# A change to a kernel

A Trainium2 kernel in Tile for eight cores. Each change is traced through the code before it is run; then its result is given, and at the end why.

## The inputs

From the reference program:

~~~python
kernel_name = 'mk_adj_resnorm_d1_adj_512_d124f0'
_drawn_inputs = setup_float32
def setup_float32(seed: int = 0):
    np.random.seed(seed)
    _w = jnp.asarray
    def _rec_inputs():
        import jax
        import jax.numpy as jnp
        _gk = jax.random.key(0)
        x = -0.0005963 + 1.001 * jax.random.normal(jax.random.fold_in(_gk, 1), (3327, 512), jnp.float32)
        _w = (1.0 + jnp.arange(3327, dtype=jnp.float32)) ** -0.5
        _w = _w / _w.mean()
        _pij = jnp.clip(0.00480914 * _w[:, None] * _w[None, :], 0.0, 1.0)
        _a = jax.random.uniform(jax.random.fold_in(_gk, 2), (3327, 3327)) < _pij
        _af = _a.astype(jnp.float32)
        adj = _af
        return x, adj
    x, adj = _rec_inputs()
    def _L0_gnn_setup():
        import jax, jax.numpy as jnp
        import numpy as np
        N = 6144
        D_IN = 512
        D_OUT = 512
        DENSITY = 0.005
        key = jax.random.key(0)
        ks = jax.random.split(key, 12)
        x = jax.random.normal(ks[0], (N, D_IN), dtype=jnp.float32)
        adj_a = (jax.random.uniform(ks[1], (N, N)) < DENSITY).astype(jnp.float32)
        adj_b = (jax.random.uniform(ks[2], (N, N)) < DENSITY).astype(jnp.float32)
        W_sa = jax.random.normal(ks[3], (D_IN, D_OUT), dtype=jnp.float32) * (1.414 / np.sqrt(D_IN + D_OUT))
        a_sa = jax.random.normal(ks[4], (1, 2 * D_OUT), dtype=jnp.float32) * (1.414 / np.sqrt(1 + 2 * D_OUT))
        stdv = 1.0 / np.sqrt(D_OUT)
        W_gcnb = jax.random.uniform(ks[5], (D_IN, D_OUT), minval=-stdv, maxval=stdv, dtype=jnp.float32)
        b_gcnb = jax.random.uniform(ks[6], (D_OUT,), minval=-stdv, maxval=stdv, dtype=jnp.float32)
        s = 1.0 / np.sqrt(2 * D_IN)
        Wa = jax.random.uniform(ks[7], (1, 2 * D_IN), minval=-s, maxval=s, dtype=jnp.float32)
        ba = jax.random.uniform(ks[8], (1,), minval=-s, maxval=s, dtype=jnp.float32)
        Wb = jax.random.uniform(ks[9], (1, 2 * D_IN), minval=-s, maxval=s, dtype=jnp.float32)
        bb = jax.random.uniform(ks[10], (1,), minval=-s, maxval=s, dtype=jnp.float32)
        return {'x': x, 'adj_a': adj_a, 'adj_b': adj_b, 'W_sa': W_sa, 'a_sa': a_sa, 'W_gcnb': W_gcnb, 'b_gcnb': b_gcnb, 'Wa': Wa, 'ba': ba, 'Wb': Wb, 'bb': bb}
    _L0_gnn_all = _L0_gnn_setup()
    _L0_gnn_in = {k: v for k, v in _L0_gnn_all.items() if k in ('W_sa', 'a_sa', 'W_gcnb', 'b_gcnb', 'Wa', 'ba', 'Wb', 'bb', )}
    del _L0_gnn_all
    return {
        "x": x,
        "adj": adj,
        "L0_gnn_W_sa": _L0_gnn_in["W_sa"],
        "L0_gnn_a_sa": _L0_gnn_in["a_sa"],
        "L0_gnn_W_gcnb": _L0_gnn_in["W_gcnb"],
        "L0_gnn_b_gcnb": _L0_gnn_in["b_gcnb"],
        "L0_gnn_Wa": _L0_gnn_in["Wa"],
        "L0_gnn_ba": _L0_gnn_in["ba"],
        "L0_gnn_Wb": _L0_gnn_in["Wb"],
        "L0_gnn_bb": _L0_gnn_in["bb"],
    }
def setup_float32(seed=0):
    import zlib
    import numpy as np
    out = dict(_drawn_inputs(seed))
    spreads = {}
    factors = {'L0_gnn_a_sa': 3.283, 'L0_gnn_b_gcnb': 21.63, 'L0_gnn_Wa': 3.196}
    for name, (base, spread) in spreads.items():
        noise = np.random.default_rng([zlib.crc32(name.encode()), seed]).standard_normal(out[name].shape)
        drawn = base * np.exp(spread * noise) if base else spread * noise
        out[name] = jnp.asarray(drawn.astype(out[name].dtype))
    for name, factor in factors.items():
        out[name] = (out[name] * factor).astype(out[name].dtype)
    return out
def setup_inputs():
    return {k: jnp.asarray(v).astype(jnp.bfloat16) for k, v in setup_float32(0).items()}
~~~

## The kernel

This version passes the check below.

~~~python
from concourse import bass, mybir
from concourse.expressions import smax
N = 3327
D = 512
NB = 26
RI = 416
JG = 832
TILES = [(0, 128), (128, 128), (256, 96), (352, 64)]
XCH = [(0, 4), (4, 8), (8, 14), (14, 20), (20, 26)]
ACH = [(0, 8), (8, 16), (16, 26)]
F32 = mybir.dt.float32
BF = mybir.dt.bfloat16
U16 = mybir.dt.int16
AF = mybir.ActivationFunctionType
OP = mybir.AluOpType
def input_shard_spec():
    return {}
def kernel(tc, ins, outs):
    nc = tc.nc
    x, adj = ins["x"], ins["adj"]
    wsa, asa = ins["L0_gnn_W_sa"], ins["L0_gnn_a_sa"]
    wg, bg = ins["L0_gnn_W_gcnb"], ins["L0_gnn_b_gcnb"]
    Wa, ba, Wb, bb = ins["L0_gnn_Wa"], ins["L0_gnn_ba"], ins["L0_gnn_Wb"], ins["L0_gnn_bb"]
    out = outs[0]
    def jbase(a):
        return JG * a - (1 if a == 3 else 0)
    from contextlib import ExitStack
    with ExitStack() as es:
        big = es.enter_context(tc.sbuf_pool(name="big", bufs=1))
        wk = es.enter_context(tc.sbuf_pool(name="wk", bufs=2))
        sm = es.enter_context(tc.sbuf_pool(name="sm", bufs=1))
        ps_sl = es.enter_context(tc.psum_pool(name="ps_sl", bufs=1))
        ps_misc = es.enter_context(tc.psum_pool(name="ps_misc", bufs=1))
        ps_st = es.enter_context(tc.psum_pool(name="ps_st", bufs=2))
        ps_acc = es.enter_context(tc.psum_pool(name="ps_acc", bufs=1))
        xs = big.tile([128, NB, D], BF, name="xs")
        adjn = big.tile([128, 13, JG], BF, name="adjn")
        at = big.tile([128, NB, RI], BF, name="at")
        mk = big.tile([128, NB, RI], U16, name="mk")
        ex = big.tile([128, NB, RI], BF, name="ex")
        ws = big.tile([128, 4, D], BF, name="ws")
        wgs = big.tile([128, 4, D], BF, name="wgs")
        a_b = sm.tile([128, 2 * D], BF, name="a_b")
        bg_b = sm.tile([128, D], BF, name="bg_b")
        wrow = sm.tile([16, 128], BF, name="wrow")
        gbias = sm.tile([128, 2], BF, name="gbias")
        pid = nc.sync.partition_id()
        st = nc.sync.snap(smax(pid * RI - 1, 0), min_val=0, max_val=7 * RI - 1)
        def load_x(eng, c):
            b0, b1 = XCH[c]
            for a in range(4):
                r0 = jbase(a) + 32 * b0
                eng.dma_start(
                    out=xs[32 * a:32 * a + 32, b0:b1, :],
                    in_=x[r0:r0 + 32 * (b1 - b0), :].rearrange("(b c) d -> c b d", c=32))
        def load_adj(eng, c):
            b0, b1 = ACH[c]
            for a in range(4):
                c0 = jbase(a) + 32 * b0
                eng.dma_start(
                    out=adjn[32 * a:32 * a + 32, :, 32 * b0:32 * b1],
                    in_=adj[bass.ds(st, RI), c0:c0 + 32 * (b1 - b0)].rearrange("(g r) c -> r g c", r=32))
        load_x(nc.scalar, 0)
        load_adj(nc.sync, 0)
        load_x(nc.scalar, 1)
        nc.gpsimd.dma_start(out=a_b[:], in_=asa[0:1, :].partition_broadcast(128))
        nc.gpsimd.dma_start(out=ws[:], in_=wsa[:, :].rearrange("(t p) o -> p t o", p=128))
        load_adj(nc.sync, 1)
        xo = []
        for t, (i0, n) in enumerate(TILES):
            xt = sm.tile([128, D], BF, name=f"xo{t}")
            nc.sync.dma_start(out=xt[:n, :], in_=x[bass.ds(st + i0, n), :])
            xo.append(xt)
        load_x(nc.scalar, 2)
        load_adj(nc.sync, 2)
        load_x(nc.scalar, 3)
        load_x(nc.scalar, 4)
        nc.gpsimd.dma_start(out=wrow[0:8, :], in_=Wa[0, :].rearrange("(t p) -> t p", p=128))
        nc.gpsimd.dma_start(out=wrow[8:16, :], in_=Wb[0, :].rearrange("(t p) -> t p", p=128))
        nc.gpsimd.dma_start(out=gbias[:, 0:1], in_=ba[None, :].partition_broadcast(128))
        nc.gpsimd.dma_start(out=gbias[:, 1:2], in_=bb[None, :].partition_broadcast(128))
        nc.gpsimd.dma_start(out=bg_b[:], in_=bg[None, :].partition_broadcast(128))
        nc.gpsimd.dma_start(out=wgs[:], in_=wg[:, :].rearrange("(t p) o -> p t o", p=128))
        ident_f = sm.tile([128, 128], F32, name="ident_f")
        nc.gpsimd.memset(ident_f[:], 1.0)
        nc.gpsimd.affine_select(out=ident_f[:], in_=ident_f[:], compare_op=OP.is_equal, fill=0.0,
                                base=0, pattern=[[-1, 128]], channel_multiplier=1)
        ident = sm.tile([128, 128], BF, name="ident")
        nc.gpsimd.tensor_copy(ident[:], ident_f[:])
        ones_f = sm.tile([128, 128], F32, name="ones_f")
        nc.gpsimd.memset(ones_f[:], 1.0)
        acc = sm.tile([128, RI], F32, name="acc")
        mhalf = sm.tile([128, 1], F32, name="mhalf")
        nc.gpsimd.memset(mhalf[:], -0.5)
        def transpose_adj(c):
            b0, b1 = ACH[c]
            if c == 0:
                nc.vector.memset(adjn[96:128, :, 0:1], 0.0)
            for b in range(b0, b1, 2):
                nc.vector.transpose(
                    at[:, b:b + 2, :].rearrange("p b (g r) -> p g b r", r=32),
                    adjn[:, :, 32 * b:32 * b + 64].rearrange("p g (b r) -> p g b r", r=32))
        psA = [ps_acc.tile([128, D], F32, name=f"psA{dt}") for dt in range(4)]
        def mm_a(b):
            for dt in range(4):
                nc.tensor.matmul(psA[dt][:, :RI], xs[:, b, 128 * dt:128 * dt + 128], at[:, b, :],
                                 start=(b == 0), stop=(b == NB - 1))
        transpose_adj(0)
        junk = sm.tile([128, D], F32, name="junk")
        v1c = sm.tile([128, 4], F32, name="v1c")
        v2c = sm.tile([128, 4], F32, name="v2c")
        dg = sm.tile([128, 4, 128], F32, name="dg")
        v2b = sm.tile([128, D], F32, name="v2b")
        v1w = sm.tile([128, 4, 2, 128], BF, name="v1w")
        v1lo = sm.tile([128, 4], F32, name="v1lo")
        v1h = sm.tile([128, 4], BF, name="v1h")
        sr = sm.tile([128, NB], F32, name="sr")
        for dt in range(4):
            nc.vector.tensor_tensor_reduce(out=junk[:], in0=ws[:, dt, :], in1=a_b[:, D:2 * D], scale=1.0, scalar=0.0,
                                           op0=OP.mult, op1=OP.add, accum_out=v2c[:, dt:dt + 1])
        for dt in range(4):
            nc.gpsimd.tensor_scalar(dg[:, dt, :], ident_f[:], v2c[:, dt:dt + 1], None, OP.mult)
        pv = ps_misc.tile([128, D], F32, name="pm")
        for dt in range(4):
            nc.tensor.matmul(pv[:, 128 * dt:128 * dt + 128], ones_f[:], dg[:, dt, :], start=True, stop=True)
        nc.scalar.copy(v2b[:], pv[:])
        for dt in range(4):
            nc.vector.tensor_tensor_reduce(out=junk[:], in0=ws[:, dt, :], in1=a_b[:, 0:D], scale=1.0, scalar=0.0,
                                           op0=OP.mult, op1=OP.add, accum_out=v1c[:, dt:dt + 1])
        nc.vector.tensor_copy(v1h[:], v1c[:])
        nc.vector.tensor_tensor(v1lo[:], v1c[:], v1h[:], OP.subtract)
        for dt in range(4):
            nc.gpsimd.tensor_scalar(v1w[:, dt, 0, :], ones_f[:], v1c[:, dt:dt + 1], None, OP.mult)
            nc.gpsimd.tensor_scalar(v1w[:, dt, 1, :], ones_f[:], v1lo[:, dt:dt + 1], None, OP.mult)
        xT = sm.tile([128, 4, RI], BF, name="xT")
        for dt in range(4):
            pt = ps_misc.tile([128, 1024], BF, name="pm")
            for t, (i0, n) in enumerate(TILES):
                nc.tensor.transpose(pt[:, i0:i0 + n], xo[t][:n, 128 * dt:128 * dt + 128], ident[:n, :n])
            nc.scalar.copy(xT[:, dt, :], pt[:, :RI])
        wT = sm.tile([128, 16], BF, name="wT")
        pw = ps_misc.tile([128, 1024], BF, name="pm")
        nc.tensor.transpose(pw[:, :16], wrow[:, :], ident[:16, :16])
        nc.scalar.copy(wT[:], pw[:, :16])
        psl = ps_sl.tile([128, D], F32, name="psl")
        for k in range(8):
            nc.tensor.matmul(psl[:, :RI], v1w[:, k // 2, k % 2, :], xT[:, k // 2, :], start=(k == 0), stop=(k == 7))
        slb = sm.tile([128, RI], F32, name="slb")
        nc.scalar.mul(slb[:], psl[:, :RI], 0.99)
        wx = sm.tile([128, 4, 3], BF, name="wx")
        nc.vector.tensor_copy(wx[:, :, 0], wT[:, 4:8])
        nc.vector.tensor_copy(wx[:, :, 1], wT[:, 12:16])
        nc.vector.tensor_copy(wx[:, :, 2], v1c[:])
        sr01 = sm.tile([128, NB], F32, name="sr01")
        for c in range(1, len(ACH)):
            transpose_adj(c)
        for b in range(NB):
            mm_a(b)
        for b in range(NB):
            nc.vector.tensor_tensor_reduce(out=junk[:], in0=xs[:, b, :], in1=v2b[:], scale=1.0, scalar=0.0,
                                           op0=OP.mult, op1=OP.add, accum_out=sr[:, b:b + 1])
        nc.vector.tensor_scalar(sr01[:], sr[:], 0.01, None, OP.mult)
        def make_e(b0, nb, c0, c1):
            w = c1 - c0
            tmp = wk.tile([128, 2, RI], F32, name="tmp")
            for k in range(nb):
                nc.vector.tensor_scalar(tmp[:, k, :w], slb[:, c0:c1], sr[:, b0 + k:b0 + k + 1], sr01[:, b0 + k:b0 + k + 1], OP.add, OP.max)
            nc.scalar.activation(ex[:, b0:b0 + nb, c0:c1], tmp[:, :nb, :w], AF.Exp, scale=-1.0)
            nc.vector.tensor_scalar(mk[:, b0:b0 + nb, c0:c1], at[:, b0:b0 + nb, c0:c1], 0.0, -1.0, OP.not_equal, OP.mult)
            e16 = ex[:, b0:b0 + nb, c0:c1].bitcast(U16)
            nc.vector.tensor_tensor(e16, e16, mk[:, b0:b0 + nb, c0:c1], OP.bitwise_and)
            for k in range(nb):
                b = b0 + k
                if b == 0:
                    nc.gpsimd.tensor_copy(acc[:, c0:c1], ex[:, b, c0:c1])
                else:
                    nc.gpsimd.tensor_tensor(acc[:, c0:c1], acc[:, c0:c1], ex[:, b, c0:c1], OP.add)
        for b in range(0, NB, 2):
            make_e(b, 2, 0, 128)
        for b in range(0, NB, 2):
            make_e(b, 2, 128, RI)
        y2 = sm.tile([128, 4, RI], BF, name="y2")
        for dt in range(4):
            nc.scalar.copy(y2[:, dt, :], psA[dt][:, :RI])
        half = sm.tile([128, 2], F32, name="half")
        nc.vector.tensor_scalar(half[:], gbias[:], 0.5, None, OP.mult)
        gates, bts, dens = [], [], []
        for t, (i0, n) in enumerate(TILES):
            pb = ps_st.tile([128, D], F32, name="pst")
            for dt in range(4):
                nc.tensor.matmul(pb[:n, :], y2[:, dt, i0:i0 + n], wgs[:, dt, :], start=(dt == 0), stop=(dt == 3))
            pg = ps_misc.tile([128, D], F32, name="pm")
            for dt in range(4):
                nc.tensor.matmul(pg[:n, 0:3], xT[:, dt, i0:i0 + n], wx[:, dt, :], start=(dt == 0), stop=False, skip_group_check=True)
            for dt in range(4):
                nc.tensor.matmul(pg[:n, 0:2], y2[:, dt, i0:i0 + n], wT[:, dt:dt + 9:8], start=False, stop=(dt == 3), skip_group_check=True)
            g = sm.tile([128, 2], F32, name=f"g{t}")
            for q in range(2):
                nc.scalar.activation(g[:n, q:q + 1], pg[:n, q:q + 1], AF.Tanh, bias=half[:n, q:q + 1], scale=0.5)
            nc.vector.tensor_scalar(g[:n, :], g[:n, :], 0.5, 0.5, OP.mult, OP.add)
            bt = sm.tile([128, D], F32, name=f"bt{t}")
            nc.vector.tensor_tensor(bt[:n, :], pb[:n, :], bg_b[:n, :], OP.add)
            nc.gpsimd.tensor_scalar(bt[:n, :], bt[:n, :], g[:n, 1:2], None, OP.mult)
            ep = sm.tile([128, 1], F32, name=f"ep{t}")
            nc.scalar.activation(ep[:n, :], pg[:n, 2:3], AF.Exp, scale=0.01)
            nc.vector.tensor_scalar(ep[:n, :], ep[:n, :], 1e-5, None, OP.mult)
            dens.append(ep)
            gates.append(g)
            bts.append(bt)
        for t, (i0, n) in enumerate(TILES):
            pe = ps_acc.tile([128, 4, n], F32, name=f"psA{t}")
            for b in range(NB):
                for dt in range(4):
                    nc.tensor.matmul(pe[:, dt, :], xs[:, b, 128 * dt:128 * dt + 128], ex[:, b, i0:i0 + n],
                                     start=(b == 0 and dt == 0), stop=(b == NB - 1), skip_group_check=True)
            pd = ps_misc.tile([128, D], F32, name="pm")
            nc.tensor.matmul(pd[:n, 0:1], acc[:, i0:i0 + n], ones_f[:, 0:1], start=True, stop=True)
            sa = sm.tile([128, 1], F32, name=f"sa{t}")
            nc.vector.tensor_tensor(sa[:n, :], pd[:n, 0:1], dens[t][:n, :], OP.add)
            nc.vector.reciprocal(sa[:n, :], sa[:n, :])
            nc.vector.tensor_tensor(sa[:n, :], sa[:n, :], gates[t][:n, 0:1], OP.mult)
            y1 = wk.tile([128, 4, 128], BF, name="y1")
            nc.vector.tensor_copy(y1[:, 0:2, :n], pe[:, 0:2, :])
            nc.scalar.copy(y1[:, 2:4, :n], pe[:, 2:4, :])
            pz = ps_st.tile([128, D], F32, name="pst")
            for dt in range(4):
                nc.tensor.matmul(pz[:n, :], y1[:, dt, :n], ws[:, dt, :], start=(dt == 0), stop=(dt == 3))
            z = wk.tile([128, D], F32, name="z")
            nc.vector.scalar_tensor_tensor(z[:n, :], pz[:n, :], sa[:n, :], bts[t][:n, :], OP.mult, OP.add)
            nc.scalar.activation(z[:n, :], z[:n, :], AF.Tanh, scale=0.5)
            y = wk.tile([128, D], F32, name="y")
            nc.vector.scalar_tensor_tensor(y[:n, :], z[:n, :], 0.5, xo[t][:n, :], OP.mult, OP.add)
            stt = sm.tile([128, 6], F32, name=f"st{t}")
            nc.vector.bn_stats(stt[:n, :], y[:n, :])
            mv = sm.tile([128, 2], F32, name=f"mv{t}")
            nc.vector.bn_aggr(mv[:n, :], stt[:n, :])
            rs = sm.tile([128, 1], F32, name=f"rs{t}")
            nc.vector.tensor_scalar(rs[:n, :], mv[:n, 1:2], 1e-5, None, OP.add)
            nc.gpsimd.tensor_tensor(rs[:n, :], rs[:n, :], mhalf[:n, :], OP.pow)
            res = sm.tile([n, D], BF, name=f"res{t}")
            nc.vector.tensor_scalar(res[:, :], y[:n, :], mv[:n, 0:1], rs[:n, :], OP.subtract, OP.mult)
            every = sm.tile([n, 8, D], BF, name=f"every{t}")
            with tc.collective(replica_groups=[list(range(8))], shared_outs=[every[:]], sems=1) as cc:
                (recv,) = cc.sems
                inc = cc.remote_dma_broadcast_einops(every[:], res[:], remote_sem=recv, repeat="R p f -> S p R f")
                cc.wait_inc(recv, inc, acquire=[every[:]])
            nc.sync.dma_start(out=out[i0:i0 + n, :], in_=every[:, 0, :])
            nc.scalar.dma_start(out=out[RI - 1:N, :].rearrange("(r q) d -> q r d", r=7)[i0:i0 + n],
                                in_=every[:, 1:8, :])
~~~

## The check

Each version is built for the chip and then run in the instruction-level simulator with its race detector on. The run must end, and the outputs must be finite and agree with the reference within bounds. A version can fail by a data race, a semaphore race, a deadlock, NaN or inf, wrong values, a read of memory that it has not written, or a refusal by the build. The simulator fills memory that was never written with NaN and refuses most reads of bytes that still belong to an earlier tile. Tile gives a tile its slot at its first write; tiles of one tag take their slots in the order in which the code first writes them, while other ready work may be reordered; a deadlock over slots is found when the kernel is built.

## Change 1, to the kernel above

~~~diff
--- before.py
+++ after.py
@@ -1,5 +1,6 @@
+from contextlib import ExitStack
 from concourse import bass, mybir
-from concourse.expressions import smax
+from concourse.expressions import smax, smin
 N = 3327
 D = 512
 NB = 26
@@ -10,12 +11,16 @@
 ACH = [(0, 8), (8, 16), (16, 26)]
 F32 = mybir.dt.float32
 BF = mybir.dt.bfloat16
-U16 = mybir.dt.int16
+I16 = mybir.dt.int16
 AF = mybir.ActivationFunctionType
 OP = mybir.AluOpType
+ET = mybir.EngineType
 def input_shard_spec():
     return {}
 def kernel(tc, ins, outs):
+    with ExitStack() as es:
+        body(tc, ins, outs, es)
+def body(tc, ins, outs, es):
     nc = tc.nc
     x, adj = ins["x"], ins["adj"]
     wsa, asa = ins["L0_gnn_W_sa"], ins["L0_gnn_a_sa"]
@@ -23,227 +28,257 @@
     Wa, ba, Wb, bb = ins["L0_gnn_Wa"], ins["L0_gnn_ba"], ins["L0_gnn_Wb"], ins["L0_gnn_bb"]
     out = outs[0]
     def jbase(a):
-        return JG * a - (1 if a == 3 else 0)
-    from contextlib import ExitStack
-    with ExitStack() as es:
-        big = es.enter_context(tc.sbuf_pool(name="big", bufs=1))
-        wk = es.enter_context(tc.sbuf_pool(name="wk", bufs=2))
-        sm = es.enter_context(tc.sbuf_pool(name="sm", bufs=1))
-        ps_sl = es.enter_context(tc.psum_pool(name="ps_sl", bufs=1))
-        ps_misc = es.enter_context(tc.psum_pool(name="ps_misc", bufs=1))
-        ps_st = es.enter_context(tc.psum_pool(name="ps_st", bufs=2))
-        ps_acc = es.enter_context(tc.psum_pool(name="ps_acc", bufs=1))
-        xs = big.tile([128, NB, D], BF, name="xs")
-        adjn = big.tile([128, 13, JG], BF, name="adjn")
-        at = big.tile([128, NB, RI], BF, name="at")
-        mk = big.tile([128, NB, RI], U16, name="mk")
-        ex = big.tile([128, NB, RI], BF, name="ex")
-        ws = big.tile([128, 4, D], BF, name="ws")
-        wgs = big.tile([128, 4, D], BF, name="wgs")
-        a_b = sm.tile([128, 2 * D], BF, name="a_b")
-        bg_b = sm.tile([128, D], BF, name="bg_b")
-        wrow = sm.tile([16, 128], BF, name="wrow")
-        gbias = sm.tile([128, 2], BF, name="gbias")
-        pid = nc.sync.partition_id()
-        st = nc.sync.snap(smax(pid * RI - 1, 0), min_val=0, max_val=7 * RI - 1)
-        def load_x(eng, c):
-            b0, b1 = XCH[c]
-            for a in range(4):
-                r0 = jbase(a) + 32 * b0
-                eng.dma_start(
-                    out=xs[32 * a:32 * a + 32, b0:b1, :],
-                    in_=x[r0:r0 + 32 * (b1 - b0), :].rearrange("(b c) d -> c b d", c=32))
-        def load_adj(eng, c):
-            b0, b1 = ACH[c]
-            for a in range(4):
-                c0 = jbase(a) + 32 * b0
-                eng.dma_start(
-                    out=adjn[32 * a:32 * a + 32, :, 32 * b0:32 * b1],
-                    in_=adj[bass.ds(st, RI), c0:c0 + 32 * (b1 - b0)].rearrange("(g r) c -> r g c", r=32))
-        load_x(nc.scalar, 0)
-        load_adj(nc.sync, 0)
-        load_x(nc.scalar, 1)
-        nc.gpsimd.dma_start(out=a_b[:], in_=asa[0:1, :].partition_broadcast(128))
-        nc.gpsimd.dma_start(out=ws[:], in_=wsa[:, :].rearrange("(t p) o -> p t o", p=128))
-        load_adj(nc.sync, 1)
-        xo = []
-        for t, (i0, n) in enumerate(TILES):
-            xt = sm.tile([128, D], BF, name=f"xo{t}")
-            nc.sync.dma_start(out=xt[:n, :], in_=x[bass.ds(st + i0, n), :])
-            xo.append(xt)
-        load_x(nc.scalar, 2)
-        load_adj(nc.sync, 2)
-        load_x(nc.scalar, 3)
-        load_x(nc.scalar, 4)
-        nc.gpsimd.dma_start(out=wrow[0:8, :], in_=Wa[0, :].rearrange("(t p) -> t p", p=128))
-        nc.gpsimd.dma_start(out=wrow[8:16, :], in_=Wb[0, :].rearrange("(t p) -> t p", p=128))
-        nc.gpsimd.dma_start(out=gbias[:, 0:1], in_=ba[None, :].partition_broadcast(128))
-        nc.gpsimd.dma_start(out=gbias[:, 1:2], in_=bb[None, :].partition_broadcast(128))
-        nc.gpsimd.dma_start(out=bg_b[:], in_=bg[None, :].partition_broadcast(128))
-        nc.gpsimd.dma_start(out=wgs[:], in_=wg[:, :].rearrange("(t p) o -> p t o", p=128))
-        ident_f = sm.tile([128, 128], F32, name="ident_f")
-        nc.gpsimd.memset(ident_f[:], 1.0)
-        nc.gpsimd.affine_select(out=ident_f[:], in_=ident_f[:], compare_op=OP.is_equal, fill=0.0,
-                                base=0, pattern=[[-1, 128]], channel_multiplier=1)
-        ident = sm.tile([128, 128], BF, name="ident")
-        nc.gpsimd.tensor_copy(ident[:], ident_f[:])
-        ones_f = sm.tile([128, 128], F32, name="ones_f")
-        nc.gpsimd.memset(ones_f[:], 1.0)
-        acc = sm.tile([128, RI], F32, name="acc")
-        mhalf = sm.tile([128, 1], F32, name="mhalf")
-        nc.gpsimd.memset(mhalf[:], -0.5)
-        def transpose_adj(c):
-            b0, b1 = ACH[c]
-            if c == 0:
-                nc.vector.memset(adjn[96:128, :, 0:1], 0.0)
-            for b in range(b0, b1, 2):
-                nc.vector.transpose(
-                    at[:, b:b + 2, :].rearrange("p b (g r) -> p g b r", r=32),
-                    adjn[:, :, 32 * b:32 * b + 64].rearrange("p g (b r) -> p g b r", r=32))
-        psA = [ps_acc.tile([128, D], F32, name=f"psA{dt}") for dt in range(4)]
-        def mm_a(b):
+        return JG * a - (1 if a >= 1 else 0)
+    big = es.enter_context(tc.sbuf_pool(name="big", bufs=1))
+    wk = es.enter_context(tc.sbuf_pool(name="wk", bufs=2))
+    sm = es.enter_context(tc.sbuf_pool(name="sm", bufs=1))
+    ps_misc = es.enter_context(tc.psum_pool(name="ps_misc", bufs=2))
+    ps_st = es.enter_context(tc.psum_pool(name="ps_st", bufs=2))
+    ps_acc = es.enter_context(tc.psum_pool(name="ps_acc", bufs=1))
+    es.enter_context(tc.manual_schedule(engines={ET.PE, ET.DVE, ET.Activation, ET.Pool, ET.SP}))
+    xs = big.tile([128, NB, D], BF, name="xs")
+    adjn = big.tile([128, 13, JG], BF, name="adjn")
+    at = big.tile([128, NB, RI], BF, name="at")
+    ex = big.tile([128, NB, RI], BF, name="ex")
+    ws = big.tile([128, 4, D], BF, name="ws")
+    wgs = big.tile([128, 4, D], BF, name="wgs")
+    bg_b = sm.tile([128, D], BF, name="bg_b")
+    wrow = sm.tile([24, 128], BF, name="wrow")
+    gbias = sm.tile([128, 2], BF, name="gbias")
+    ident_f = sm.tile([128, 128], F32, name="ident_f")
+    ident = sm.tile([128, 128], BF, name="ident")
+    ones_f = sm.tile([128, 1], F32, name="ones_f")
+    acc = sm.tile([128, RI], F32, name="acc")
+    mhalf = sm.tile([128, 1], F32, name="mhalf")
+    nc.gpsimd.memset(ident_f[:], 1.0)
+    nc.gpsimd.affine_select(out=ident_f[:], in_=ident_f[:], compare_op=OP.is_equal, fill=0.0,
+                            base=0, pattern=[[-1, 128]], channel_multiplier=1)
+    nc.vector.tensor_copy(ident[:], ident_f[:])
+    nc.gpsimd.memset(ones_f[:], 1.0)
+    nc.gpsimd.memset(mhalf[:], -0.5)
+    nc.scalar.dma_start(out=ws[:], in_=wsa[:, :].rearrange("(t p) o -> p t o", p=128))
+    nc.scalar.dma_start(out=wrow[0:8, :], in_=asa[0, :].rearrange("(t p) -> t p", p=128))
+    nc.scalar.dma_start(out=wrow[8:16, :], in_=Wa[0, :].rearrange("(t p) -> t p", p=128))
+    nc.scalar.dma_start(out=wrow[16:24, :], in_=Wb[0, :].rearrange("(t p) -> t p", p=128))
+    def load_x(eng, c):
+        b0, b1 = XCH[c]
+        for a in range(4):
+            r0 = jbase(a) + 32 * b0
+            eng.dma_start(
+                out=xs[32 * a:32 * a + 32, b0:b1, :],
+                in_=x[r0:r0 + 32 * (b1 - b0), :].rearrange("(b c) d -> c b d", c=32))
+    def load_adj(eng, c):
+        b0, b1 = ACH[c]
+        for a in range(4):
+            c0 = jbase(a) + 32 * b0
+            eng.dma_start(
+                out=adjn[32 * a:32 * a + 32, :, 32 * b0:32 * b1],
+                in_=adj[bass.ds(st, RI), c0:c0 + 32 * (b1 - b0)].rearrange("(g r) c -> r g c", r=32))
+    load_x(nc.scalar, 0)
+    pid = nc.sync.partition_id()
+    st = nc.sync.snap(smax(smin(pid * RI - smin(pid >> 1, 1), 7 * RI - 1), 0), min_val=0, max_val=7 * RI - 1)
+    load_adj(nc.sync, 0)
+    xo = []
+    for t, (i0, n) in enumerate(TILES):
+        xt = sm.tile([128, D], BF, name=f"xo{t}")
+        nc.sync.dma_start(out=xt[:n, :], in_=x[bass.ds(st + i0, n), :])
+        xo.append(xt)
+    load_x(nc.sync, 1)
+    load_adj(nc.sync, 1)
+    load_x(nc.sync, 2)
+    load_adj(nc.sync, 2)
+    load_x(nc.sync, 3)
+    load_x(nc.sync, 4)
+    nc.sync.dma_start(out=wgs[:], in_=wg[:, :].rearrange("(t p) o -> p t o", p=128))
+    nc.sync.dma_start(out=gbias[:, 0:1], in_=ba[None, :].partition_broadcast(128))
+    nc.sync.dma_start(out=gbias[:, 1:2], in_=bb[None, :].partition_broadcast(128))
+    nc.sync.dma_start(out=bg_b[:], in_=bg[None, :].partition_broadcast(128))
+    aw = sm.tile([128, 24], BF, name="aw")
+    wtt = sm.tile([128, 4, D], BF, name="wtt")
+    pw = ps_misc.tile([128, 1024], BF, name="pm")
+    nc.tensor.transpose(pw[:, :24], wrow[:, :], ident[:24, :24])
+    nc.scalar.copy(aw[:], pw[:, :24])
+    for q in range(2):
+        pq = ps_st.tile([128, 2, D], BF, name="pst")
+        for k in range(2):
             for dt in range(4):
-                nc.tensor.matmul(psA[dt][:, :RI], xs[:, b, 128 * dt:128 * dt + 128], at[:, b, :],
-                                 start=(b == 0), stop=(b == NB - 1))
-        transpose_adj(0)
-        junk = sm.tile([128, D], F32, name="junk")
-        v1c = sm.tile([128, 4], F32, name="v1c")
-        v2c = sm.tile([128, 4], F32, name="v2c")
-        dg = sm.tile([128, 4, 128], F32, name="dg")
-        v2b = sm.tile([128, D], F32, name="v2b")
-        v1w = sm.tile([128, 4, 2, 128], BF, name="v1w")
-        v1lo = sm.tile([128, 4], F32, name="v1lo")
-        v1h = sm.tile([128, 4], BF, name="v1h")
-        sr = sm.tile([128, NB], F32, name="sr")
-        for dt in range(4):
-            nc.vector.tensor_tensor_reduce(out=junk[:], in0=ws[:, dt, :], in1=a_b[:, D:2 * D], scale=1.0, scalar=0.0,
-                                           op0=OP.mult, op1=OP.add, accum_out=v2c[:, dt:dt + 1])
-        for dt in range(4):
-            nc.gpsimd.tensor_scalar(dg[:, dt, :], ident_f[:], v2c[:, dt:dt + 1], None, OP.mult)
-        pv = ps_misc.tile([128, D], F32, name="pm")
-        for dt in range(4):
-            nc.tensor.matmul(pv[:, 128 * dt:128 * dt + 128], ones_f[:], dg[:, dt, :], start=True, stop=True)
-        nc.scalar.copy(v2b[:], pv[:])
-        for dt in range(4):
-            nc.vector.tensor_tensor_reduce(out=junk[:], in0=ws[:, dt, :], in1=a_b[:, 0:D], scale=1.0, scalar=0.0,
-                                           op0=OP.mult, op1=OP.add, accum_out=v1c[:, dt:dt + 1])
-        nc.vector.tensor_copy(v1h[:], v1c[:])
-        nc.vector.tensor_tensor(v1lo[:], v1c[:], v1h[:], OP.subtract)
-        for dt in range(4):
-            nc.gpsimd.tensor_scalar(v1w[:, dt, 0, :], ones_f[:], v1c[:, dt:dt + 1], None, OP.mult)
-            nc.gpsimd.tensor_scalar(v1w[:, dt, 1, :], ones_f[:], v1lo[:, dt:dt + 1], None, OP.mult)
-        xT = sm.tile([128, 4, RI], BF, name="xT")
-        for dt in range(4):
-            pt = ps_misc.tile([128, 1024], BF, name="pm")
+                ot = 2 * q + k
+                nc.tensor.transpose(pq[:, k, 128 * dt:128 * dt + 128], ws[:, dt, 128 * ot:128 * ot + 128], ident[:, :])
+        if q == 0:
+            nc.scalar.copy(wtt[:, 0:2, :], pq[:])
+        else:
+            nc.vector.tensor_copy(wtt[:, 2:4, :], pq[:])
+    pv = ps_misc.tile([128, 4, 2], F32, name="pm")
+    for dt in range(4):
+        for ot in range(4):
+            nc.tensor.matmul(pv[:, dt, :], wtt[:, ot, 128 * dt:128 * dt + 128], aw[:, ot:ot + 5:4],
+                             start=(ot == 0), stop=(ot == 3))
+    vf = sm.tile([128, 4, 2], F32, name="vf")
+    vhl = sm.tile([128, 4, 2, 2], BF, name="vhl")
+    nc.vector.tensor_copy(vf[:], pv[:])
+    nc.vector.tensor_copy(vhl[:, :, :, 0], vf[:])
+    nc.vector.tensor_tensor(vhl[:, :, :, 1], vf[:], vhl[:, :, :, 0], OP.subtract)
+    psA = [ps_acc.tile([128, D], F32, name=f"psA{dt}") for dt in range(4)]
+    def mm_a(b, dt):
+        nc.tensor.matmul(psA[dt][:, :RI], xs[:, b, 128 * dt:128 * dt + 128], at[:, b, :],
+                         start=(b == 0), stop=(b == NB - 1))
+    def transpose_adj(b):
+        nc.vector.transpose(
+            at[:, b:b + 2, :].rearrange("p b (g r) -> p g b r", r=32),
+            adjn[:, :, 32 * b:32 * b + 64].rearrange("p g (b r) -> p g b r", r=32))
+    nc.vector.memset(adjn[32:64, :, 0:1], 0.0)
+    for b in range(0, 8, 2):
+        transpose_adj(b)
+    for b in range(0, 4):
+        for dt in range(4):
+            mm_a(b, dt)
+    xT = sm.tile([128, 4, RI], BF, name="xT")
+    for h in range(2):
+        pt = ps_st.tile([128, 2, D], BF, name="pst")
+        for k in range(2):
+            dt = 2 * h + k
             for t, (i0, n) in enumerate(TILES):
-                nc.tensor.transpose(pt[:, i0:i0 + n], xo[t][:n, 128 * dt:128 * dt + 128], ident[:n, :n])
-            nc.scalar.copy(xT[:, dt, :], pt[:, :RI])
-        wT = sm.tile([128, 16], BF, name="wT")
-        pw = ps_misc.tile([128, 1024], BF, name="pm")
-        nc.tensor.transpose(pw[:, :16], wrow[:, :], ident[:16, :16])
-        nc.scalar.copy(wT[:], pw[:, :16])
-        psl = ps_sl.tile([128, D], F32, name="psl")
-        for k in range(8):
-            nc.tensor.matmul(psl[:, :RI], v1w[:, k // 2, k % 2, :], xT[:, k // 2, :], start=(k == 0), stop=(k == 7))
-        slb = sm.tile([128, RI], F32, name="slb")
-        nc.scalar.mul(slb[:], psl[:, :RI], 0.99)
-        wx = sm.tile([128, 4, 3], BF, name="wx")
-        nc.vector.tensor_copy(wx[:, :, 0], wT[:, 4:8])
-        nc.vector.tensor_copy(wx[:, :, 1], wT[:, 12:16])
-        nc.vector.tensor_copy(wx[:, :, 2], v1c[:])
-        sr01 = sm.tile([128, NB], F32, name="sr01")
-        for c in range(1, len(ACH)):
-            transpose_adj(c)
+                nc.tensor.transpose(pt[:, k, i0:i0 + n], xo[t][:n, 128 * dt:128 * dt + 128], ident[:n, :n])
+        nc.scalar.copy(xT[:, 2 * h:2 * h + 2, :], pt[:, :, :RI])
+    psr = ps_misc.tile([32, 13, 2], F32, name="pm")
+    for q in range(13):
+        for dt in range(4):
+            nc.tensor.matmul(psr[:, q, :], xT[:, dt, 32 * q:32 * q + 32], vhl[:, dt, 1, :],
+                             start=(dt == 0), stop=(dt == 3))
+    srm = sm.tile([32, 13], F32, name="srm")
+    srh = sm.tile([32, 13], F32, name="srh")
+    nc.vector.tensor_copy(srh[:], psr[:, :, 0])
+    nc.vector.tensor_tensor(srm[:], srh[:], psr[:, :, 1], OP.add)
+    srg = sm.tile([32, 8, 13], F32, name="srg")
+    with tc.collective(replica_groups=[list(range(8))], shared_outs=[srg[:]], sems=1) as cc:
+        (recv,) = cc.sems
+        inc = cc.remote_dma_broadcast_einops(srg[:], srm[:], remote_sem=recv, repeat="R p f -> S p R f")
+        cc.wait_inc(recv, inc, acquire=[srg[:]])
+    psl = ps_misc.tile([128, D], F32, name="pm")
+    for k in range(8):
+        nc.tensor.matmul(psl[:, :RI], vhl[:, k // 2, 0, k % 2:k % 2 + 1].to_broadcast([128, 128]), xT[:, k // 2, :],
+                         start=(k == 0), stop=(k == 7))
+    slb = sm.tile([128, RI], F32, name="slb")
+    nc.scalar.mul(slb[:], psl[:, :RI], 0.99)
+    for b in range(8, 16, 2):
+        transpose_adj(b)
+    sr = sm.tile([128, NB], F32, name="sr")
+    sr01 = sm.tile([128, NB], F32, name="sr01")
+    for a in range(4):
+        nc.scalar.copy(sr[32 * a:32 * a + 32, :].rearrange("p (h f) -> p h f", h=2), srg[:, 2 * a:2 * a + 2, :])
+    nc.vector.tensor_scalar(sr01[:], sr[:], 0.01, None, OP.mult)
+    y2 = sm.tile([128, 4, RI], BF, name="y2")
+    def make_e(b0):
+        tmp = wk.tile([128, 2, RI], F32, name="tmp")
+        mk = wk.tile([128, 2, RI], I16, name="mk")
+        for k in range(2):
+            b = b0 + k
+            nc.vector.tensor_scalar(tmp[:, k, :], slb[:], sr[:, b:b + 1], sr01[:, b:b + 1], OP.add, OP.max)
+        nc.scalar.activation(ex[:, b0:b0 + 2, :], tmp[:], AF.Exp, scale=-1.0)
+        nc.vector.tensor_scalar(mk[:], at[:, b0:b0 + 2, :], 0.0, -1.0, OP.not_equal, OP.mult)
+        return mk
+    def mask_e(b0, mk):
+        e16 = ex[:, b0:b0 + 2, :].bitcast(I16)
+        nc.vector.tensor_tensor(e16, e16, mk[:], OP.bitwise_and)
+        for b in (b0, b0 + 1):
+            if b == 0:
+                nc.gpsimd.tensor_copy(acc[:], ex[:, b, :])
+            else:
+                nc.gpsimd.tensor_tensor(acc[:], acc[:], ex[:, b, :], OP.add)
+    for b in range(4, NB - 4):
+        for dt in range(4):
+            mm_a(b, dt)
+    for dt in range(4):
+        for b in range(NB - 4, NB):
+            mm_a(b, dt)
+    prev = None
+    for k in range(13):
+        mk = make_e(2 * k)
+        if k < 5:
+            transpose_adj(16 + 2 * k)
+        if prev is not None:
+            mask_e(*prev)
+        prev = (2 * k, mk)
+        if k == 8:
+            for dt in range(4):
+                nc.scalar.copy(y2[:, dt, :], psA[dt][:, :RI])
+    mask_e(*prev)
+    half = sm.tile([128, 2], F32, name="half")
+    nc.vector.tensor_scalar(half[:], gbias[:], 0.5, None, OP.mult)
+    gates, bts, eps = [], [], []
+    def stage_b(t):
+        i0, n = TILES[t]
+        pb = ps_st.tile([128, D], F32, name="pst")
+        for dt in range(4):
+            nc.tensor.matmul(pb[:n, :], y2[:, dt, i0:i0 + n], wgs[:, dt, :], start=(dt == 0), stop=(dt == 3))
+        pg = ps_misc.tile([128, D], F32, name="pm")
+        for dt in range(4):
+            nc.tensor.matmul(pg[:n, 2:3], xT[:, dt, i0:i0 + n], vhl[:, dt, 0, 0:1], start=(dt == 0), stop=(dt == 3))
+        for dt in range(4):
+            nc.tensor.matmul(pg[:n, 0:2], xT[:, dt, i0:i0 + n], aw[:, 12 + dt:21 + dt:8], start=(dt == 0), stop=False)
+        for dt in range(4):
+            nc.tensor.matmul(pg[:n, 0:2], y2[:, dt, i0:i0 + n], aw[:, 8 + dt:17 + dt:8], start=False, stop=(dt == 3))
+        g = sm.tile([128, 2], F32, name=f"g{t}")
+        for q in range(2):
+            nc.scalar.activation(g[:n, q:q + 1], pg[:n, q:q + 1], AF.Tanh, bias=half[:n, q:q + 1], scale=0.5)
+        nc.gpsimd.tensor_scalar(g[:n, :], g[:n, :], 0.5, 0.5, OP.mult, OP.add)
+        ep = sm.tile([128, 1], F32, name=f"ep{t}")
+        nc.scalar.activation(ep[:n, :], pg[:n, 2:3], AF.Exp, scale=0.01)
+        bt = sm.tile([128, D], F32, name=f"bt{t}")
+        bm = wk.tile([128, D], F32, name="bm")
+        nc.scalar.activation(bt[:n, :], pb[:n, :], AF.Copy, scale=g[:n, 1:2])
+        nc.gpsimd.tensor_scalar(bm[:n, :], bg_b[:n, :], g[:n, 1:2], None, OP.mult)
+        nc.gpsimd.tensor_tensor(bt[:n, :], bt[:n, :], bm[:n, :], OP.add)
+        eps.append(ep)
+        gates.append(g)
+        bts.append(bt)
+    everys = [sm.tile([n, 8, D], BF, name=f"every{t}") for t, (i0, n) in enumerate(TILES)]
+    cc = es.enter_context(tc.collective(replica_groups=[list(range(8))], shared_outs=[e[:] for e in everys], sems=4))
+    def stage_a(t, pe):
+        i0, n = TILES[t]
+        y1 = wk.tile([128, 4, 128], BF, name="y1")
+        nc.vector.tensor_copy(y1[:, 0:2, :n], pe[:, 0:2, :])
+        nc.scalar.copy(y1[:, 2:4, :n], pe[:, 2:4, :])
+        pd = ps_misc.tile([128, D], F32, name="pm")
+        nc.tensor.matmul(pd[:n, 0:1], acc[:, i0:i0 + n], ones_f[:, 0:1], start=True, stop=True)
+        sa = sm.tile([128, 1], F32, name=f"sa{t}")
+        nc.vector.tensor_scalar(sa[:n, :], eps[t][:n, :], 1e-5, pd[:n, 0:1], OP.mult, OP.add)
+        nc.vector.reciprocal(sa[:n, :], sa[:n, :])
+        nc.vector.tensor_tensor(sa[:n, :], sa[:n, :], gates[t][:n, 0:1], OP.mult)
+        pz = ps_st.tile([128, D], F32, name="pst")
+        for dt in range(4):
+            nc.tensor.matmul(pz[:n, :], y1[:, dt, :n], ws[:, dt, :], start=(dt == 0), stop=(dt == 3))
+        z = wk.tile([128, D], F32, name="z")
+        nc.vector.scalar_tensor_tensor(z[:n, :], pz[:n, :], sa[:n, :], bts[t][:n, :], OP.mult, OP.add)
+        nc.scalar.activation(z[:n, :], z[:n, :], AF.Tanh, scale=0.5)
+        y = wk.tile([128, D], F32, name="y")
+        nc.vector.scalar_tensor_tensor(y[:n, :], z[:n, :], 0.5, xo[t][:n, :], OP.mult, OP.add)
+        stt = sm.tile([128, 6], F32, name=f"st{t}")
+        nc.vector.bn_stats(stt[:n, :], y[:n, :])
+        mv = sm.tile([128, 2], F32, name=f"mv{t}")
+        nc.vector.bn_aggr(mv[:n, :], stt[:n, :])
+        rs = sm.tile([128, 1], F32, name=f"rs{t}")
+        nc.vector.tensor_scalar(rs[:n, :], mv[:n, 1:2], 1e-5, None, OP.add)
+        nc.gpsimd.tensor_tensor(rs[:n, :], rs[:n, :], mhalf[:n, :], OP.pow)
+        res = sm.tile([n, D], BF, name=f"res{t}")
+        nc.vector.tensor_scalar(res[:, :], y[:n, :], mv[:n, 0:1], rs[:n, :], OP.subtract, OP.mult)
+        every = everys[t]
+        inc = cc.remote_dma_broadcast_einops(every[:], res[:], remote_sem=cc.sems[t], repeat="R p f -> S p R f")
+        cc.wait_inc(cc.sems[t], inc, acquire=[every[:]])
+        nc.sync.dma_start(out=out[i0:i0 + n, :], in_=every[:, 0, :])
+        nc.sync.dma_start(out=out[RI:2 * RI, :][i0:i0 + n, :], in_=every[:, 1, :])
+        nc.sync.dma_start(out=out[2 * RI - 1:N, :].rearrange("(r q) d -> q r d", r=6)[i0:i0 + n],
+                          in_=every[:, 2:8, :])
+    pend = None
+    for t, (i0, n) in enumerate(TILES):
+        pe = ps_acc.tile([128, 4, n], F32, name=f"psA{t}")
         for b in range(NB):
-            mm_a(b)
-        for b in range(NB):
-            nc.vector.tensor_tensor_reduce(out=junk[:], in0=xs[:, b, :], in1=v2b[:], scale=1.0, scalar=0.0,
-                                           op0=OP.mult, op1=OP.add, accum_out=sr[:, b:b + 1])
-        nc.vector.tensor_scalar(sr01[:], sr[:], 0.01, None, OP.mult)
-        def make_e(b0, nb, c0, c1):
-            w = c1 - c0
-            tmp = wk.tile([128, 2, RI], F32, name="tmp")
-            for k in range(nb):
-                nc.vector.tensor_scalar(tmp[:, k, :w], slb[:, c0:c1], sr[:, b0 + k:b0 + k + 1], sr01[:, b0 + k:b0 + k + 1], OP.add, OP.max)
-            nc.scalar.activation(ex[:, b0:b0 + nb, c0:c1], tmp[:, :nb, :w], AF.Exp, scale=-1.0)
-            nc.vector.tensor_scalar(mk[:, b0:b0 + nb, c0:c1], at[:, b0:b0 + nb, c0:c1], 0.0, -1.0, OP.not_equal, OP.mult)
-            e16 = ex[:, b0:b0 + nb, c0:c1].bitcast(U16)
-            nc.vector.tensor_tensor(e16, e16, mk[:, b0:b0 + nb, c0:c1], OP.bitwise_and)
-            for k in range(nb):
-                b = b0 + k
-                if b == 0:
-                    nc.gpsimd.tensor_copy(acc[:, c0:c1], ex[:, b, c0:c1])
-                else:
-                    nc.gpsimd.tensor_tensor(acc[:, c0:c1], acc[:, c0:c1], ex[:, b, c0:c1], OP.add)
-        for b in range(0, NB, 2):
-            make_e(b, 2, 0, 128)
-        for b in range(0, NB, 2):
-            make_e(b, 2, 128, RI)
-        y2 = sm.tile([128, 4, RI], BF, name="y2")
-        for dt in range(4):
-            nc.scalar.copy(y2[:, dt, :], psA[dt][:, :RI])
-        half = sm.tile([128, 2], F32, name="half")
-        nc.vector.tensor_scalar(half[:], gbias[:], 0.5, None, OP.mult)
-        gates, bts, dens = [], [], []
-        for t, (i0, n) in enumerate(TILES):
-            pb = ps_st.tile([128, D], F32, name="pst")
             for dt in range(4):
-                nc.tensor.matmul(pb[:n, :], y2[:, dt, i0:i0 + n], wgs[:, dt, :], start=(dt == 0), stop=(dt == 3))
-            pg = ps_misc.tile([128, D], F32, name="pm")
-            for dt in range(4):
-                nc.tensor.matmul(pg[:n, 0:3], xT[:, dt, i0:i0 + n], wx[:, dt, :], start=(dt == 0), stop=False, skip_group_check=True)
-            for dt in range(4):
-                nc.tensor.matmul(pg[:n, 0:2], y2[:, dt, i0:i0 + n], wT[:, dt:dt + 9:8], start=False, stop=(dt == 3), skip_group_check=True)
-            g = sm.tile([128, 2], F32, name=f"g{t}")
-            for q in range(2):
-                nc.scalar.activation(g[:n, q:q + 1], pg[:n, q:q + 1], AF.Tanh, bias=half[:n, q:q + 1], scale=0.5)
-            nc.vector.tensor_scalar(g[:n, :], g[:n, :], 0.5, 0.5, OP.mult, OP.add)
-            bt = sm.tile([128, D], F32, name=f"bt{t}")
-            nc.vector.tensor_tensor(bt[:n, :], pb[:n, :], bg_b[:n, :], OP.add)
-            nc.gpsimd.tensor_scalar(bt[:n, :], bt[:n, :], g[:n, 1:2], None, OP.mult)
-            ep = sm.tile([128, 1], F32, name=f"ep{t}")
-            nc.scalar.activation(ep[:n, :], pg[:n, 2:3], AF.Exp, scale=0.01)
-            nc.vector.tensor_scalar(ep[:n, :], ep[:n, :], 1e-5, None, OP.mult)
-            dens.append(ep)
-            gates.append(g)
-            bts.append(bt)
-        for t, (i0, n) in enumerate(TILES):
-            pe = ps_acc.tile([128, 4, n], F32, name=f"psA{t}")
-            for b in range(NB):
-                for dt in range(4):
-                    nc.tensor.matmul(pe[:, dt, :], xs[:, b, 128 * dt:128 * dt + 128], ex[:, b, i0:i0 + n],
-                                     start=(b == 0 and dt == 0), stop=(b == NB - 1), skip_group_check=True)
-            pd = ps_misc.tile([128, D], F32, name="pm")
-            nc.tensor.matmul(pd[:n, 0:1], acc[:, i0:i0 + n], ones_f[:, 0:1], start=True, stop=True)
-            sa = sm.tile([128, 1], F32, name=f"sa{t}")
-            nc.vector.tensor_tensor(sa[:n, :], pd[:n, 0:1], dens[t][:n, :], OP.add)
-            nc.vector.reciprocal(sa[:n, :], sa[:n, :])
-            nc.vector.tensor_tensor(sa[:n, :], sa[:n, :], gates[t][:n, 0:1], OP.mult)
-            y1 = wk.tile([128, 4, 128], BF, name="y1")
-            nc.vector.tensor_copy(y1[:, 0:2, :n], pe[:, 0:2, :])
-            nc.scalar.copy(y1[:, 2:4, :n], pe[:, 2:4, :])
-            pz = ps_st.tile([128, D], F32, name="pst")
-            for dt in range(4):
-                nc.tensor.matmul(pz[:n, :], y1[:, dt, :n], ws[:, dt, :], start=(dt == 0), stop=(dt == 3))
-            z = wk.tile([128, D], F32, name="z")
-            nc.vector.scalar_tensor_tensor(z[:n, :], pz[:n, :], sa[:n, :], bts[t][:n, :], OP.mult, OP.add)
-            nc.scalar.activation(z[:n, :], z[:n, :], AF.Tanh, scale=0.5)
-            y = wk.tile([128, D], F32, name="y")
-            nc.vector.scalar_tensor_tensor(y[:n, :], z[:n, :], 0.5, xo[t][:n, :], OP.mult, OP.add)
-            stt = sm.tile([128, 6], F32, name=f"st{t}")
-            nc.vector.bn_stats(stt[:n, :], y[:n, :])
-            mv = sm.tile([128, 2], F32, name=f"mv{t}")
-            nc.vector.bn_aggr(mv[:n, :], stt[:n, :])
-            rs = sm.tile([128, 1], F32, name=f"rs{t}")
-            nc.vector.tensor_scalar(rs[:n, :], mv[:n, 1:2], 1e-5, None, OP.add)
-            nc.gpsimd.tensor_tensor(rs[:n, :], rs[:n, :], mhalf[:n, :], OP.pow)
-            res = sm.tile([n, D], BF, name=f"res{t}")
-            nc.vector.tensor_scalar(res[:, :], y[:n, :], mv[:n, 0:1], rs[:n, :], OP.subtract, OP.mult)
-            every = sm.tile([n, 8, D], BF, name=f"every{t}")
-            with tc.collective(replica_groups=[list(range(8))], shared_outs=[every[:]], sems=1) as cc:
-                (recv,) = cc.sems
-                inc = cc.remote_dma_broadcast_einops(every[:], res[:], remote_sem=recv, repeat="R p f -> S p R f")
-                cc.wait_inc(recv, inc, acquire=[every[:]])
-            nc.sync.dma_start(out=out[i0:i0 + n, :], in_=every[:, 0, :])
-            nc.scalar.dma_start(out=out[RI - 1:N, :].rearrange("(r q) d -> q r d", r=7)[i0:i0 + n],
-                                in_=every[:, 1:8, :])
+                nc.tensor.matmul(pe[:, dt, :], xs[:, b, 128 * dt:128 * dt + 128], ex[:, b, i0:i0 + n],
+                                 start=(b == 0 and dt == 0), stop=(b == NB - 1), skip_group_check=True)
+            if t == 0 and b in (7, 12, 17, 22):
+                stage_b((b - 7) // 5)
+            if t > 0 and b == 7:
+                stage_a(*pend)
+        pend = (t, pe)
+    stage_a(*pend)
~~~

### Trace

1. The hunks, in order.
 - Header: imports `smin`, renames `U16` to `I16`, adds `ET`; `kernel` now calls `body`.
 - `jbase`: the minus one applies for `a >= 1`.
 - Pools: `ps_sl` is gone and `ps_misc` has 2 bufs. `manual_schedule` covers five engines.
 - Tiles: `mk` moves to `wk`; `a_b`, `junk`, `dg`, `v2b`, `v1w` go; `wrow` is [24,128]; `ones_f` is [128,1].
 - `st` gets a new formula; the loads are redistributed over queues.
 - v1 and v2 come from PE through `wtt`, `aw`, `pv`, `vhl`.
 - Row scores come from `psr`, `srm` and a new collective into `srg`.
 - `make_e` is split into `make_e` and `mask_e`, pipelined by one.
 - `stage_b` and `stage_a` are interleaved with the `pe` matmuls.
 - One collective with `sems=4` covers all of `everys`; the output is three DMAs per tile.

2. Row partition. `smax(smin(pid * RI - smin(pid >> 1, 1), 7 * RI - 1), 0)` gives 0, 416, 831, 1247, 1663, 2079, 2495, 2911 for cores 0 to 7. The last end is 2911+416 = 3327, in bounds. `jbase` gives 0, 831, 1663, 2495, ending at 2495+832 = 3327. Core 2a starts at `jbase(a)` and core 2a+1 at `jbase(a)+416`, for every a.

3. Is a column counted twice? Group 0 covers columns 0 to 831 and group 1 starts at 831, so column 831 occurs twice. `nc.vector.memset(adjn[32:64, :, 0:1], 0.0)` zeros the second copy for all rows, before the first transpose in DVE order. That reaches `at` partition 32, b=0, and its mask also makes `ex` zero there. The other groups abut: 831+832 = 1663 and 1663+832 = 2495. Closed.

4. Output. Slot 0 fills rows 0..415, slot 1 fills 416..831, and slots 2..7 start at 831 with 6*416 = 2496 rows, ending at 3327. Row 831 is written by slot 2 in tile 0 and by slot 1 in tile 3. Are these two DMAs ordered? The Trainium skill's DMA page says one queue does not order them; Tile's write-after-write tracking on `out` must add the wait. Both DMAs are Tile instructions on overlapping `out` ranges, and cores 1 and 2 compute the same row from the same x and adjacency. No failure follows.

5. v1 and v2. `wrow` rows 0-3 are a's first half, 4-7 its second, 8-15 Wa, 16-23 Wb. `wtt[o, ot, i]` holds W transposed: `ws[:, dt, 128*ot...]` goes to `pq[:, k, 128*dt...]`, with ot = 2q+k. `aw[:, ot:ot+5:4]` picks columns ot and ot+4, so `pv[:, dt, 0]` is v1 and `[..,1]` is v2. Each dt group closes before the next `start`, which clears bits and not data. `vhl` holds hi at index 0 and lo at 1, matching the previous hi/lo split.

6. Scores. `psr[:, q, :]` contracts `xT[:, dt, 32q:32q+32]` with `vhl[:, dt, 1, :]`: hi and lo of v2, added into `srm`. The add takes `srh` from SBUF and one PSUM input, which obeys the single-PSUM-input limit. `srm[p, q]` is local row 32q+p. The copy sends `srg[:, 2a:2a+2, :]` to `sr[32a:32a+32]` as h, f with b = 13h+f. For a=1, b=14, c=3: slot 3, q=1, row 1247+35 = 1282; `xs` has 831+448+3 = 1282. They agree. All 128 partitions and 26 columns of `sr` are written before `sr01` reads them.

7. `psl` uses `vhl[:, k // 2, 0, k % 2:k % 2 + 1].to_broadcast([128, 128])` as stationary operand. Is a zero step legal? The pattern is partitions from dim 0, then step 0 with count 128; the skill's tensor engine page puts zero inside the column-step range for fast weight load. The values equal the old `v1w` columns. What the builder thinks of the method is not printed.

8. Gates. `aw[:, 12 + dt:21 + dt:8]` gives 12+dt and 20+dt, the second halves, with x; `8 + dt:17 + dt:8` gives the first halves with y2, as before. For dt=3 the ends 24 and 20 fit. The group on `pg[:n, 2:3]` stops before the `0:2` group starts. `ep` uses v1 hi, which equals the former bf16 `wx` column.

9. Other operands. `bt` is pb*g plus bg*g, equal to the old (pb+bg)*g. The GpSimd instructions touch `g`, `bg_b`, `bm`, `bt`, all SBUF. `activation(... AF.Copy, scale=g[:n, 1:2])` has a per-partition scale, which the scalar page lists. `tensor_scalar(sa, eps, 1e-5, pd[:n, 0:1])` has a PSUM pointer scalar, which does not count as a tensor input, and only one pointer.

10. Space. PSUM: `pm` 2, `pst` 2, `psA0..3` 4, eight banks, each tile at most 2048 bytes (`pq` is 2*512*2, `pe` 4*128*4). SBUF shrinks: `mk` falls from 21632 bytes to 3328, and `bm` and `wtt` add 4096 each.

11. Does fixed order deadlock at the first slots? `pst`: pq0, pq1, pt0, pt1; pt0 waits on Act's copy of pq0, pt1 on DVE's copy of pq1, both earlier in their engines' orders. `pm`: pw, pv, psr, psl; psr waits for the `aw` copy, psl for the `vf` copy. PE emits `mm_a` 0..3 first, needing transposes 0 and 2, which DVE emits without waiting for the collective. Closed.

12. The loop. PE's `mm_a` up to b=25 needs the transposes 16..24 from trips k=0..4. DVE trip k waits on exp(k-2) for `tmp` and on exp(k-1) for `mask_e`. Act's y2 copies follow exp(8) and wait for PE, which needs DVE only through k=4, whose last mask needs exp(3). No cycle. At k=12, `mk` reuses the slot whose `mask_e(10)` was emitted in trip 11. After the loop `mask_e(*prev)` handles b=24,25, so every `ex` block is masked.

13. The tail. `pe` for t=0 takes psA0 after y2's copies. `stage_b` comes at b=7,12,17,22, that is t=0..3. pb2 waits for bt0 on Act, which waits for g on Pool, which waits behind all `acc` adds; those wait on DVE masks and Act exps, none on the later PE work. pg2 waits for `ep` of t=0. `stage_a(0)` comes at t=1, b=7, when pz waits on bt2 and pd on `ep` of t=2. The final call covers t=3. DVE and Act both read `pe`'s bank, but the bank tracker serialises them. No cycle.

14. Collectives. Can one core hold the others? Every core runs the same order and sends `srm` before its wait, and the data of that send come only from x, W and a. In the tail, each tile has its own `cc.sems[t]`, so its wait cannot be met by another tile's increments, and each send precedes its wait. The output DMAs read `every` after `acquire=[every[:]]`. The context stays open over other work; its handshake code is not printed, so that stays a residual risk.

15. Weighing. No certain fault was found. The riskiest new access is the read of `srg` into `sr` across the new collective; `cc.wait_inc(recv, inc, acquire=[srg[:]])` orders it, and step 6's index check closes the values. The rest is builder acceptance of the broadcast stationary operand, the long-open collective under manual order and the `>>` expression. The forecast is a pass.

Verdict before the run: it passes the check (chance of passing: 77 in 100).

### Result

The version read memory that it had not written, or went out of bounds.

~~~text
concourse.bass_interp.WorkerFailure: Worker process crashed during simulation: 1 (exit code 1), 2 (exit code 1), 3 (exit code 1), 4 (exit code 1), 5 (exit code 1), 6 (exit code 1), 7 (exit code 1), 8 (exit code 1)
Worker 1 raised RuntimeError: Attempt to read data for sbuf tensor at_116 (id: 8) accessed memory that's uninitialized
(The other workers' errors are in this exception's `raised`, and on stderr.)
~~~

## Trying a fix

The message says that a read of `at` (its tensor `at_116`, id 8) met bytes never written. Before the `mm_a` loops over b = 4 to 25, the code transposes only 0 to 15: `range(0, 8, 2)`, then `range(8, 16, 2)`. Blocks 16 to 25 come from `transpose_adj(16 + 2 * k)`, written later, in trips k = 0 to 4. A read takes its dependency from writes earlier in program order, so `mm_a(16, dt)` waits for none of these; the transposes wait for it instead. Step 12 assumed the opposite direction. The change set this off by moving the transposes below the matmuls. A repair must put each producer first. Moving the reads of 16 to 25 into trip 4, behind its transpose, keeps every engine's own order and precedes the `y2` copies. No other printed use precedes its producer.

~~~diff
--- before.py
+++ after.py
@@ -186,9 +186,6 @@
             else:
                 nc.gpsimd.tensor_tensor(acc[:], acc[:], ex[:, b, :], OP.add)
-    for b in range(4, NB - 4):
-        for dt in range(4):
-            mm_a(b, dt)
-    for dt in range(4):
-        for b in range(NB - 4, NB):
+    for b in range(4, 16):
+        for dt in range(4):
             mm_a(b, dt)
     prev = None
@@ -197,4 +194,11 @@
         if k < 5:
             transpose_adj(16 + 2 * k)
+        if k == 4:
+            for b in range(16, NB - 4):
+                for dt in range(4):
+                    mm_a(b, dt)
+            for dt in range(4):
+                for b in range(NB - 4, NB):
+                    mm_a(b, dt)
         if prev is not None:
             mask_e(*prev)
~~~

Every `mm_a` now follows its block's transpose in the code, so it waits for the write. PE's own sequence is unchanged, each `psA` group still runs b = 0 to 25, and the copies at k = 8 follow it. DVE reaches trip 4 without needing these matmuls, so no cycle arises; no space is added. The remaining risk is a later fault that the early crash hid, in the broadcast operand, the collective left open or the output writes. Chance of passing: 82 in 100.

The patched version passed the check.

The pass confirms that tracing `mm_a` for blocks 16 to 25 behind their transposes is enough; the patched version was not run on a chip. The patch cures the fault: the matmuls now have the transposes as their producers. PE's own order of matmuls stays as it was, the transposes stay interleaved with `make_e`, and no part of the change is given up. The code shows no second place to mend.

## Why change 1 failed

The rule, which rests on how Tile builds its dependencies, is that for its data Tile makes a read depend only on writes traced before it. Program order decides, even under the manual schedule.

In the original kernel both `transpose_adj` calls for the later chunks preceded the whole `mm_a` loop, so each block of `at` had its write before its read.

On the chip the values would be wrong too: PE would multiply whatever bytes SBUF held there into `psA`, and so into `y2` (not run).

The trace in hindsight. Step 12 went wrong: "PE's `mm_a` up to b=25 needs the transposes 16..24 from trips k=0..4." It saw the right pair and treated the need as a wait that Tile would add. It then looked only for a cycle and never asked whether the writer is traced before the reader. Counting the blocks written above the two `mm_a` loops, 16 of 26, would have shown the fault. Step 15's forecast rests on step 12, and the access it calls riskiest, the read of `srg`, is not the one that failed.

Step 11 says PE emits `mm_a` 0..3 first; the `wrow` and `ws` transposes and the `pv` matmuls come earlier on PE. Step 14 treats `cc.wait_inc` as something a core executes after its send. By default it executes nothing; later accesses to the `acquire=` buffers wait. Neither slip changes the result. The trace named no second fault, and the patched version showed none.

To carry over. When a change in Tile moves a producer into a later loop to interleave it, check for every block index that its write is traced before its read; a later write becomes a successor of that read, never its source.
